# A change to a kernel

A Trainium2 kernel in raw Bass. Each change is traced through the code before it is run; then its result is given, and at the end why.

## The inputs

The reference program's inputs, by name, type and shape:

~~~text
x: float32 [4, 48, 256, 256]
L0_conv_qkv_w: float32 [144, 48, 1, 1]
L0_conv_dw_w: float32 [144, 1, 3, 3]
L0_conv_proj_w: float32 [48, 48, 1, 1]
L0_conv_temperature: float32 [1, 1, 1]
L1_conv_down_w: float32 [48, 48, 5]
L1_conv_down_b: float32 [48]
L1_conv_right_w: float32 [48, 48, 5]
L1_conv_right_b: float32 [48]
L1_conv_left_w: float32 [48, 48, 5]
L1_conv_left_b: float32 [48]
L2_conv_w_hidden: float32 [288, 48, 1, 1]
L2_conv_b_hidden: float32 [288]
L2_conv_w_dw: float32 [288, 1, 3, 3]
L2_conv_b_dw: float32 [288]
L2_conv_gamma: float32 [96]
L2_conv_beta: float32 [96]
L2_conv_w_out: float32 [48, 96, 1, 1]
L2_conv_b_out: float32 [48]
L3_conv_w_in: float32 [288, 48]
L3_conv_w_dw: float32 [288, 1, 3, 3]
L3_conv_fft_mask: float32 [288, 1, 1, 8, 5]
L3_conv_w_out: float32 [48, 144]
~~~

## The kernel

This version passes the check below. Parts that the changes do not touch are left out, as marked.

~~~python
from contextlib import ExitStack
import numpy as np
import concourse.bass as bass
from concourse import mybir
from concourse.alu_op_type import AluOpType as ALU
F32 = mybir.dt.float32
ACT = mybir.ActivationFunctionType
AX = mybir.AxisListType
B, C, H, W = 4, 48, 256, 256
PH, PW = H + 2, W + 2
PH3 = 266
GROUP_EPS = 1e-5
R = 8
NBLK = H // R
HI = 64
PP = HI + C
# ... lines 17 to 19 left out
HW2 = W // 2
WB = 16
WBLK = W // WB
# ... lines 23 to 33 left out
    for row in (2, 0):
# ... lines 35 to 52 left out
def shape_constants():
# ... lines 54 to 73 left out
    row = np.zeros((128, 2), np.float32)
    row[:, 0] = 1
    row[C, 0], row[C, 1] = 0, 1
# ... lines 77 to 231 left out
def stage_setup(nc, D, S):
    C3 = 3 * C
    TAPS = 9
    SLOT = 3
    GROUPS = -(-PPOS // SLOT)
    with nc.cleanup_on_exit(), ExitStack() as ctx:
        def sb(name, shape):
            return ctx.enter_context(nc.sbuf_tensor(f"l3w_{name}", shape, F32))
        def sem(name):
            return nc.alloc_semaphore(f"l3w_{name}")
# ... lines 242 to 246 left out
        consts, scaled, stored, zeroed, cleared = (sem(n) for n in ("consts", "scaled", "stored", "zeroed", "cleared"))
# ... lines 248 to 281 left out
        def _(act):
# ... lines 283 to 290 left out
            for name, last in (("x1", PH - H - 1), ("x3", PH3 - H - 1)):
                flat = D[name].rearrange("b c h w -> (b c) h w")
                for k in range(2):
                    part = flat[k * C2:(k + 1) * C2]
# ... lines 295 to 305 left out
        def _(pe):
            pe.wait_ge(scaled, 3)
            for g in range(0, GROUPS, 2):
# ... lines 309 to 311 left out
                for slot in range(SLOT):
                    todo = [terms(pos) if pos < PPOS else [] for pos in ((g + part) * SLOT + slot for part in range(2))]
                    for i in range(max(len(todo[0]), len(todo[1]))):
                        for half in range(2):
                            for part in range(2):
                                if i < len(todo[part]):
                                    t, q = todo[part][i]
                                    rows = slice(part * 64, (part + 1) * 64)
# ... lines 320 to 325 left out
def spread_moments(nc, pe, t, mom_ready, n, spread):
    pe.wait_ge(mom_ready, n)
    rows = t["mom"].shape[0]
    nc.tensor.matmul(t["ps"][:, 0:2 * B], t["sel"][0:rows, :], t["mom"][:].rearrange("p t b -> p (t b)"),
                     start=True, stop=True).then_inc(spread, 1)
# ... lines 331 to 339 left out
def norm_of_groups(nc, dve, S, t, spread, chain, rooted):
    gn, ch, var = S["gn"], t["ch"], t["var"]
    dve.wait_ge(spread, 1)
    nc.vector.tensor_copy(ch[:].rearrange("p t b -> p (t b)"), t["ps"][:, 0:2 * B]).then_inc(chain, 1)
# ... lines 344 to 357 left out
def stage_l0_attention(nc, D, S):
    O = 2 * C
    C1 = C + 1
    BUF, PASSES = 4, NBLK // 4
    ODD = HI
    LAST = ODD + C1
# ... lines 364 to 366 left out
    NCH = 25
    with nc.cleanup_on_exit(), ExitStack() as ctx:
        def sb(name, shape):
            return ctx.enter_context(nc.sbuf_tensor(f"l0a_{name}", shape, F32))
        def pb(name):
            return ctx.enter_context(nc.psum_tensor(f"l0a_{name}", [128, 512], F32))
        def sem(name):
            return nc.alloc_semaphore(f"l0a_{name}")
        x = sb("x", [128, BUF, R, 6, C1])
        xc, xk = sb("xc", [128, B, 2, 2, 3, C1]), sb("xk", [4, B, 5, C1])
        first, others = sb("first", [9, O]), sb("others", [9, TERMS, O])
# ... lines 378 to 388 left out
        sc, e, at = sb("sc", [C, C]), sb("e", [C, C]), sb("at", [C, O])
# ... lines 390 to 393 left out
        loaded = [sem(f"loaded{k}") for k in range(BUF)]
# ... lines 395 to 397 left out
        p_turned, turned, exped, mixed = (sem(n) for n in ("p_turned", "turned", "exped", "mixed"))
# ... lines 399 to 401 left out
        def width(c):
# ... lines 403 to 420 left out
        def _(pe):
# ... lines 422 to 429 left out
            def line(k, y, dy, o, lo, begin, end):
                ks, ys = ((k * R + y - dy) // R) % BUF, (y - dy) % R
                e0, n = (2, 3) if dy == 0 else (0, 5)
                for odd in range(2):
                    last = nc.tensor.matmul(o[odd * ODD:odd * ODD + C1, lo:lo + n * C1], x[:, ks, ys, 2 + odd, :],
                                            x[:, k, y, e0 + odd:e0 + odd + n, :].rearrange("p e c -> p (e c)"),
                                            start=begin, stop=end, skip_group_check=True)
                return last
            def lines(turn_of_k, k, y, top, bottom):
                if y == 0:
                    pe.wait_ge(loaded[k], turn_of_k * 16 + 16)
                row = y if top else R
# ... lines 442 to 556 left out
        def _(dve):
# ... lines 558 to 569 left out
            gn = S["gn"]
# ... lines 571 to 648 left out
    nc.vector.scalar_tensor_tensor(out=lb[:], in0=e[1][:], scalar=S["gn"][0:C + 1, bass.ds(b, 1), 1],
                                   in1=tmp[:], op0=ALU.mult, op1=ALU.add).then_inc(lb_ready, 1)
def stage_l0_apply(nc, D, S, NB):
    O = HI + C
    K = HI + C + 1
    TAPS = 9
    WIN = R + 2
    BUF = 4
# ... lines 657 to 660 left out
    with nc.cleanup_on_exit(), ExitStack() as ctx:
        def sb(name, shape):
            return ctx.enter_context(nc.sbuf_tensor(f"l0b_{name}", shape, F32))
        def pb(name):
            return ctx.enter_context(nc.psum_tensor(f"l0b_{name}", [128, 512], F32))
        def sem(name):
            return nc.alloc_semaphore(f"l0b_{name}")
# ... lines 668 to 684 left out
        loaded = [sem(f"loaded{k}") for k in range(BUF)]
        copied, copying, cleared, mixing = sem("copied"), sem("copying"), sem("cleared"), sem("mixing")
        stored = [sem(f"stored{k}") for k in range(2)]
# ... lines 688 to 690 left out
        def rows(part, k, first):
            return x[part, k, :].rearrange("p (r w) -> p r w", w=PW)[:, first:first + 3:2, :]
        @block.sync
        def _(sp):
# ... lines 695 to 699 left out
            for b in range(NB):
                with sp.Fori(0, NBLK // BUF) as i:
                    for k in range(BUF):
                        sp.wait_ge(added, i * (2 * BUF) + ((b * NBLK + k) * 2 + 2))
                        src = D["x_in"][b:b + 1, :, bass.ds(i * (BUF * R) + k * R, WIN), :]
# ... lines 705 to 743 left out
        def _(pe):
            for b in range(NB):
# ... lines 746 to 753 left out
                with pe.Fori(0, NBLK // BUF) as i:
                    for k in range(BUF):
                        pe.wait_ge(copied, i * BUF + (b * NBLK + k + 1))
                        for n in range(2):
                            pe.wait_ge(added, i * (2 * BUF) + ((b * NBLK + k) * 2 + n + AHEAD - 1))
                            pe.sem_inc(mixing, 1)
                            for step in range(5):
                                for rt, h in ORDER[n]:
                                    first, end = LIMIT[n, rt, h]
                                    t = first + step
                                    if t < end:
                                        part = slice(rt * HI, rt * HI + C + 1)
# ... lines 766 to 773 left out
        def _(dve):
            nc.vector.memset(w[:], 0.0)
            nc.vector.memset(out[:], 0.0).then_inc(bordered, 1)
            dve.sem_inc(added, AHEAD)
            for k in range(2):
                dve.sem_inc(stored[k], 32)
                dve.sem_inc(stored_b[k], 32)
# ... lines 781 to 783 left out
            for b in range(NB):
# ... lines 785 to 795 left out
                with dve.Fori(0, NBLK // BUF) as i:
                    for k in range(BUF):
                        kk = k % 2
                        for n in range(2):
                            group = i * (2 * BUF) + ((b * NBLK + k) * 2 + n)
                            if n == 0:
                                dve.wait_ge(stored[kk], i * 64 + (b * (NBLK // 2) + k // 2 + 1) * 32)
                                dve.wait_ge(blocked, i * (2 * BUF) + (b * NBLK + k) * 2)
                            place = out[:, kk, 2 * n:2 * n + 2, 1:W + 1]
                            dve.wait_ge(conv_done[0], i * (4 * BUF) + ((b * NBLK + k) * 2 + n) * 2 + 2)
                            nc.vector.tensor_tensor(
                                place, bank[2 * n][0:O, :].rearrange("p (r w) -> p r w", r=2),
                                rows(slice(0, O), k, 4 * n + 1)[:, :, 1:W + 1],
                                ALU.add).then_inc(halved, 1)
                            dve.wait_ge(conv_done[1], i * (4 * BUF) + ((b * NBLK + k) * 2 + n) * 2 + 2)
                            dve.wait_ge(halved, group + 1)
                            nc.vector.tensor_tensor(
                                place, bank[2 * n + 1][0:O, :].rearrange("p (r w) -> p r w", r=2), place,
                                ALU.add).then_inc(added, 1)
                        dve.wait_ge(added, i * (2 * BUF) + (AHEAD + (b * NBLK + k + 1) * 2))
                        dve.sem_inc(counting, 1)
# ... lines 817 to 823 left out
def stage_l1_vertical(nc, D, S):
    CH, NCH, SL = 16, H // 16, 4
    GI = B // 2
    LAST = H - 1
    STEPS = 2 * LAST
    TAPS, HALO = 5, 2
    RH = CH // 2
    PART = HW2 + HALO
    with nc.cleanup_on_exit(), ExitStack() as ctx:
        def sb(name, shape):
# ... lines 834 to 850 stand in the diff
        product = [sem("product0"), sem("product1")]
        state = [sem("state0"), sem("state1")]
        block = ctx.enter_context(nc.Block())
        def side(h):
            return slice(h * HI, h * HI + C)
        def up_step(h):
# ... lines 857 to 872 stand in the diff
            def load_x(c, pace):
# ... lines 874 to 893 stand in the diff
                    here = tile[side(h), c % SL, g]
                    yield here.rearrange("p r w -> p (r w)") if tile is whole else here.rearrange("p r i w -> p (r i w)"), \
# ... lines 896 to 902 stand in the diff
                            pace(4 * g + 2 * h + t)
                            sp.dma_start(there, here).then_inc(saved[c % SL], 16)
            def load_down(c, pace):
# ... lines 906 to 912 stand in the diff
                            pace(4 * g + 2 * h + t)
# ... lines 914 to 921 stand in the diff
                    sp.dma_start(dst.rearrange("c n q v u -> c (n q) (v u)"),
                                 turn_w[side(i % 2), k, i // 2].rearrange("p n q v u -> p (n q) (v u)"))\
                      .then_inc(stored[k], 16)
                    pace(2 * i + 1)
                    for h in range(2):
                        dst = D["up"][i, 0, :, h * (WBLK // 2):(h + 1) * (WBLK // 2), :, c * RH:(c + 1) * RH, :]
                        sp.dma_start(dst.rearrange("c n q v u -> c (n q) (v u)"),
                                     turn_p[side(h), k, i // 2, i % 2].rearrange("p n q v u -> p (n q) (v u)"))\
                          .then_inc(stored[k], 16)
            def going_down(c, half):
                return lambda m: sp.wait_ge(state[1], max(c * CH + half * RH + m, 1))
            def going_up(c, half):
                return lambda m: sp.wait_ge(state[1], up_step(c * CH + CH - 1 - half * RH - m))
            def at_once(m):
                pass
            load_x(0, at_once)
            sp.dma_start(w[:], D["l1_down"]).then_inc(consts, 16)
            sp.dma_start(bias[:], D["l1_down_b"]).then_inc(consts, 16)
# ... lines 940 to 946 stand in the diff
                    save_down(c - 1, going_down(c, 0))
# ... lines 948 to 1050 stand in the diff
            nc.vector.memset(gn_p[:], 0.0)
# ... lines 1052 to 1061 stand in the diff
                for g in range(2):
                    if n <= LAST and (at % CH == 0 or n == 1):
# ... lines 1064 to 1076 stand in the diff
    GI = B // 2
    V = H // 2
    LAST = W - 1
    STEPS = 2 * LAST
    with nc.cleanup_on_exit(), ExitStack() as ctx:
        def sb(name, shape):
            return ctx.enter_context(nc.sbuf_tensor(f"l1h_{name}", shape, F32))
        def sem(name):
            return nc.alloc_semaphore(f"l1h_{name}")
        Y = sb("columns", [C2, SL, B, V * WB])
        Z = sb("blocks", [C2, 2, B, V * WB])
        ring = sb("ring", [C2, 2, DEEP, GI, V + 2])
        w, bias = sb("w", [C2, 2, 3, C2]), sb("bias", [C2, 2])
        ps = [ctx.enter_context(nc.psum_tensor(f"l1h_ps{g}", [128, 512], F32)) for g in range(2)]
        unused = ctx.enter_context(nc.psum_tensor("l1h_unused", [128, V * WB], F32))
        sums, counted = sb("sums", [C2, 2, B, WBLK]), sem("counted")
        norm = {n: sb(n, shape) for n, shape in (("sel", [128, 128]), ("mom", [C2, 2, B]), ("ch", [128, 2, B]),
                                                 ("var", [128, B]), ("root", [128, B]))}
        norm["ps"] = ctx.enter_context(nc.psum_tensor("l1h_norm", [128, 512], F32))
        aggregated, mom_ready, spread_, normed, rooted = (
            sem(n) for n in ("aggregated", "mom_ready", "spread_", "normed", "rooted"))
        consts, bordered, first = sem("consts"), sem("bordered"), sem("first")
# ... lines 1099 to 1102 left out
        product = [sem("product0"), sem("product1")]
        state = [sem("state0"), sem("state1")]
# ... lines 1105 to 1107 left out
        def left_step(x):
            return 2 * LAST - x
# ... lines 1110 to 1124 left out
        def _(sp):
            sp.dma_start(w[:].rearrange("p a s m -> p (a s m)"), D["l1_w"].rearrange("p a s m -> p (a s m)"))\
              .then_inc(consts, 16)
            sp.dma_start(bias[:], D["l1_b"]).then_inc(consts, 16)
            sp.dma_start(norm["sel"][0:C2], D["k_sel2"]).then_inc(consts, 16)
            def load_up(c):
                if c >= SL:
                    for g in range(2):
                        sp.wait_ge(state[g], (c - SL) * WB + WB - 1)
# ... lines 1134 to 1142 left out
            def load_right(c):
                k = left_slot(c)
                sp.wait_ge(z_stored[c % 2], 64 * (c // 2 + 1))
                if c < WBLK - 1 - SL:
                    sp.wait_ge(y_stored[k], 64 * ((WBLK - 1 - SL - c) // SL + 1))
                    sp.wait_ge(counted, 2 * B * (WBLK - c - SL))
# ... lines 1149 to 1151 left out
                else:
                    for g in range(2):
                        sp.wait_ge(state[g], LAST if c == WBLK - 3 else (c + 1) * WB - 1)
# ... lines 1155 to 1289 left out
def stage_l2(nc, D, S):
# ... lines 1291 to 1293 left out
    RP = R // 2
# ... lines 1295 to 1301 left out
    NR, NX = 3, 3
    with nc.cleanup_on_exit(), ExitStack() as ctx:
        def sb(name, shape):
            return ctx.enter_context(nc.sbuf_tensor(f"l2_{name}", shape, F32))
        def pb(name):
            return ctx.enter_context(nc.psum_tensor(f"l2_{name}", [128, 512], F32))
        def sem(name):
            return nc.alloc_semaphore(f"l2_{name}")
# ... lines 1310 to 1344 left out
        loaded = [sem(f"loaded{k}") for k in range(NR)]
# ... lines 1346 to 1355 left out
        stored = [sem(f"stored{k}") for k in range(2)]
# ... lines 1357 to 1410 left out
        def _(sp):
# ... lines 1412 to 1422 left out
            def load(n):
# ... lines 1424 to 1429 left out
                for s, first in ((1, 0), (0, 1)):
                    src = D["x2"][b:b + 1, :, s, :, bass.ds(blk * RP + first, RP + 1), :]
# ... lines 1432 to 1492 left out
        def _(pe):
# ... lines 1494 to 1503 left out
            def filters(p, b, g):
# ... lines 1505 to 1519 left out
                for i in (0, 3):
                    rows = slice(i // 3 * HI, i // 3 * HI + 58)
# ... lines 1522 to 1582 left out
        def _(act):
# ... lines 1584 to 1604 left out
            def normalise(q, g):
                act.wait_ge(shift_out, 2 * q + g + 1)
                act.wait_ge(t_out, 2 * q + g + 7)
                for m in range(4):
                    last = nc.scalar.activation(y[:, g, m, :], iv[:, m * C2:(m + 1) * C2], ACT.Identity,
                                                scale=rsd[:, g, m:m + 1], bias=shift[:, g, m:m + 1])
# ... lines 1611 to 1659 left out
                last = nc.vector.scalar_tensor_tensor(out=lb[:, b, :], in0=e2[:], scalar=S["gn"][0:C + 1, b, 1:2],
                                                      in1=tmp[:, b, :], op0=ALU.mult, op1=ALU.add)
# ... lines 1662 to 1783 left out
def stage_l3(nc, D, S):
# ... lines 1785 to 1787 left out
    CH = C // 2
# ... lines 1789 to 1804 left out
    with nc.cleanup_on_exit(), ExitStack() as ctx:
        def sb(name, shape):
            return ctx.enter_context(nc.sbuf_tensor(f"l3_{name}", shape, F32))
        def pb(name):
            return ctx.enter_context(nc.psum_tensor(f"l3_{name}", [128, 512], F32))
        def sem(name):
            return nc.alloc_semaphore(f"l3_{name}")
# ... lines 1812 to 1827 left out
        x_loaded, res_loaded, stored = sem("x_loaded"), sem("res_loaded"), sem("stored")
        a_done, a_out, b_done, b_out = sem("a_done"), sem("a_out"), sem("b_done"), sem("b_out")
        e_done, e_out = [sem("e_done0"), sem("e_done1")], [sem("e_out0"), sem("e_out1")]
        f_done, f_out = [sem("f_done0"), sem("f_done1")], sem("f_out")
# ... lines 1832 to 1839 left out
        def turned(u, i):
# ... lines 1841 to 1858 left out
        def _(sp):
# ... lines 1860 to 1862 left out
            def load_x(q, ty, n, first):
                if not first:
                    sp.wait_ge(a_done, n * AB - (AB - YR))
                    sp.wait_ge(b_done, n * AB - (AB - YR))
                for s in range(2):
                    at = B * NBLK if isinstance(ty, int) and ty == BANDS - 1 else ty + (q + 2 * s) * NBLK
                    src = D["x3p"][bass.ds(at + 2, 1)]
                    sp.dma_start(x[s * HI:s * HI + C].rearrange("p t x -> p (t x)"), src.rearrange("a c n -> (a c) n"))\
                      .then_inc(x_loaded, 16)
                    sp.dma_start(x[s * HI + C:s * HI + C + 1].rearrange("p t x -> p (t x)"), D["k_ones3"][bass.ds(ty, 1), :])\
                      .then_inc(x_loaded, 16)
            def store(n):
                sp.wait_ge(f_out, n * 4)
                for side in range(2):
                    sp.dma_start(D["out"][n - 1, side], out[side * HI:side * HI + C].rearrange("p s k n -> p (s k n)"))\
                      .then_inc(stored, 16)
            def load_residual(q, ty, n, first):
                if not first:
                    sp.wait_ge(stored, n * 32)
                for s in range(2):
                    for p in range(4):
                        src = D["x3"][q + 2 * s, :, ty * 8 + 2 * p:ty * 8 + 2 * p + 2, 1:W + 1]
# ... lines 1885 to 1897 left out
            sp.wait_ge(stored, 2 * BANDS * 32)
        @block.tensor
        def _(pe):
            def channels(q, n, first):
                pe.wait_ge(x_loaded, n * 64 + 64)
                for g, size in enumerate(SIZES):
                    if not first and g == 0:
                        for k, count in enumerate(turned_up_to(n * 3 - 2, TG - 1)):
                            pe.wait_ge(e_out[k], count)
                        if n > 1:
                            pe.wait_ge(f_out, (n - 1) * 4)
# ... lines 1909 to 1911 left out
                    pe.sem_inc(mixing, 1)
                    for t in range(size):
                        tx = STARTS[g] + t
                        for s, bank in enumerate(slots[MIX_SLOTS[g % 4]]):
                            k = slice(s * HI, s * HI + C + 1)
# ... lines 1917 to 1922 left out
            def convolve(n, j):
                for g, size in enumerate(CSIZES):
# ... lines 1925 to 1934 left out
                    for i in range(size):
                        for part in range(2):
                            c = (2 * j + part) * CH + CSTARTS[g] + i
                            for half, done in ((0, a_done), (1, b_done)):
                                bank = slots[CONV_SLOTS[g]][half]
                                k = slice(half * 64, (half + 1) * 64)
                                last = nc.tensor.matmul(bank[part * 64:(part + 1) * 64, i * PPOS:(i + 1) * PPOS], y[k, c, :],
                                                        d[k, c, :], start=True, stop=True, skip_group_check=True)
                                if i == size - 1 and part == 1:
                                    last.then_inc(done, 1)
            def transpose(n, j, first):
                u = n * 3 + j
                pe.wait_ge(a_out, n * AB + (YR + (j + 1) * COMP))
                pe.wait_ge(b_out, n * AB + (YR + (j + 1) * COMP))
# ... lines 1949 to 1955 stand in the diff
                    elif u > 0 and i < 2:
                        k, count = turned(u - 1, (12, 9)[i])
                        pe.wait_ge(e_out[k], count)
                    elif u > 0:
                        k, count = turned(u - 1, (10, 11)[i - 2])
                        pe.wait_ge(e_out[k], count)
                    if j == 2 and i < 4 and n < 2 * BANDS - 1:
                        pe.wait_ge((a_out, b_out)[i % 2], (n + 1) * AB + YR - 2)
                    for q in range(TS * i, min(TS * i + TS, TILES)):
                        at = (q - TS * i) * 128
                        last = nc.tensor.transpose(e[i % 4][0:LANES, at:at + 128], flat[:, q * 128:q * 128 + LANES],
                                                   S["k_ident"][:])
                    last.then_inc(e_done[turned(u, i)[0]], 1)
            def project(n, part):
                for k in range(2):
                    pe.wait_ge(e_out[k], min(n * 3 + part, 2 * BANDS * 3) * E[k])
                pe.wait_ge(gate_out, n * 12 + (2 * part - 2))
                if part == 1:
                    pe.wait_ge(f_out, n * 4 - 2)
                for j in range(3):
                    for side in range(2):
                        for s in range(2):
                            k = slice(s * HI, s * HI + C)
                            last = nc.tensor.matmul(e[2 + s][side * HI:side * HI + C, :], wout[k, j, :],
                                                    flat_piece(n - 1, j, 2 * part + side)[k], start=(j == 0), stop=(j == 2),
                                                    skip_group_check=True)
                            if j == 2 and side == 1:
# ... lines 1983 to 2003 left out
        def read_y(eng, copy, s, n, first, done, other, ready, between):
            for g, size in enumerate(SIZES):
                if g == 0 and not first:
                    eng.wait_ge(other, n * AB)
                eng.wait_ge(done, n * AB + (g + 1))
                bank = slots[MIX_SLOTS[g % 4]][s]
                m0 = s * TX + STARTS[g]
                copy(y[:, :, m0:m0 + size], bank[:, 0:size * C3].rearrange("p (t c) -> p c t", c=C3)).then_inc(ready, 1)
                between(g)
        def read_turn(eng, copy, half, n, j, g, done, ready):
            at = n * AB + YR + j * COMP + g
            eng.wait_ge(done, at + 1)
# ... lines 2016 to 2018 left out
        def read_spread(eng, copy, n, j, i):
            u = n * 3 + j
            tiles = slice(TS * i, min(TS * i + TS, TILES))
            if u > 0:
                eng.wait_ge(gate_out, u * 4 - 4 + pieces_of(i))
                if tiles.stop > 40:
                    eng.wait_ge(saved, u)
            k, count = turned(u, i)
            eng.wait_ge(e_done[k], count)
# ... lines 2028 to 2034 left out
        def _(act):
            def copy(o, i):
                return nc.scalar.activation(o, i, ACT.Copy)
# ... lines 2038 to 2072 left out
        def _(dve):
# ... lines 2074 to 2080 left out
                    last = nc.vector.tensor_copy(lt[:, q, s * HI + C:s * HI + C + 1], S["gn"][0:C, b, 1:2])
# ... lines 2082 to 2102 left out
            def residual(n, part, s):
                dve.wait_ge(f_done[s], n * 2 + (part - 1))
# ... lines 2105 to 2107 left out
                nc.vector.tensor_tensor(o, e[2 + s][0:LANES, :].rearrange("p (x m) -> p m x", x=8), o, ALU.add)\
                    .then_inc(f_out, 1)
# ... lines 2110 to 2136 left out
            for part in range(2):
                for s in range(2):
                    residual(2 * BANDS, part, s)
        @block.gpsimd
        def _(pool):
            def join(pairs):
                s = spread[:, pairs]
                nc.gpsimd.tensor_tensor(s[:, :, 8, :, 0:TX - 1], s[:, :, 8, :, 0:TX - 1], s[:, :, 0, :, 1:TX], ALU.add)\
                    .then_inc(joined, 1)
                nc.gpsimd.tensor_tensor(s[:, :, 1, :, 1:TX], s[:, :, 1, :, 1:TX], s[:, :, 9, :, 0:TX - 1], ALU.add)\
                    .then_inc(joined, 1)
            def slab(q, ty, n, first, last):
                for j in range(3):
# ... lines 2150 to 2152 left out
                    join(slice(0, 2))
                    pool.wait_ge(joined, u * 4 + 2)
                    if ty == 0:
                        pool.sem_inc(added, 1)
                    else:
                        pool.wait_ge(saved, u - 2)
                        nc.gpsimd.tensor_tensor(inner(0), inner(0), strip[:, j], ALU.add).then_inc(added, 1)
                    for k in range(2):
                        pool.wait_ge(e_out[k], (u + 1) * E[k])
                    join(slice(2, PAIRS))
                    pool.wait_ge(joined, u * 4 + 4)
                    pool.wait_ge(added, u + 1)
                    pool.wait_ge(gate_out, u * 4 + 4)
                    pool.sem_inc(saving, 1)
                    nc.gpsimd.tensor_copy(strip[:, j], inner(4)).then_inc(saved, 1)
# ... lines 2168 to 2174 stand in the diff
        S = {n: ctx.enter_context(nc.sbuf_tensor(n, shape, F32)) for n, shape in (
            ("k_onesrow", [128, 2]), ("k_ident", [128, 128]),
            ("gn", [128, B, 2]), ("gn1", [128, B]),
            ("mt", [C, B * C]))}
        stage_setup(nc, D, S)
        if "A" in stages:
            stage_l0_attention(nc, D, S)
        if "B" in stages:
            stage_l0_apply(nc, D, S, NB)
        if "1" in stages:
            stage_l1_vertical(nc, D, S)
# ... lines 2186 to 2190 left out
def by_image(blocks):
    v = blocks.reshape(2, NBLK + 1, 2, C, 2, 2, 2, W).transpose(6, 0, 3, 1, 5, 2, 4, 7).reshape(B, C, (NBLK + 1) * R, W)
    return np.ascontiguousarray(v[:, :, 1:H + 1, :])
def kernel(**inputs):
# ... lines 2195 to 2198 left out
    D = {n: nc.dram_tensor(n + "_dram", a.shape, F32, kind="ExternalInput").ap() for n, a in arrays.items()}
    for n, shape in SCRATCH.items():
        D[n] = nc.dram_tensor(n + "_dram", shape, F32, kind="Internal").ap()
    D["out"] = nc.dram_tensor("out_dram", OUTS["out"], F32, kind="ExternalOutput").ap()
# ... lines 2203 to 2205 left out
~~~

## The check

Each version is built for the chip and then run in the instruction-level simulator with its race detector on. The run must end, and the outputs must be finite and agree with the reference within bounds. A version can fail by a data race, a semaphore race, a deadlock, NaN or inf, wrong values, a read of memory that it has not written, or a refusal by the build. The simulator fills memory that was never written with NaN and refuses most reads of bytes that still belong to an earlier tile.

## Change 1, to the kernel above

~~~diff
--- before.py
+++ after.py
@@ -834,17 +834,22 @@
             return ctx.enter_context(nc.sbuf_tensor(f"l1v_{name}", shape, F32))
         def sem(name):
             return nc.alloc_semaphore(f"l1v_{name}")
-        whole = sb("whole", [PP, SL, GI, RH, W + 2 * HALO])
-        parted = sb("parted", [PP, SL, GI, RH, 2, PART + 2 * HALO])
+        whole = sb("whole", [PP, SL, GI, RH, W])
+        parted = sb("parted", [PP, SL, GI, RH, 2, PART])
         turn_w = sb("turn_w", [PP, 2, GI, WBLK, 2, RH, WB // 2])
         turn_p = sb("turn_p", [PP, 2, GI, 2, WBLK // 2, 2, RH, WB // 2])
         keep = sb("keep", [PP, GI, 2, PART])
+        ring_w = sb("ring_w", [PP, GI, 2, W + 2 * HALO])
+        ring_p = sb("ring_p", [PP, GI, 2, 2, PART + 2 * HALO])
         w, bias = sb("w", [PP, TAPS, C]), sb("bias", [PP, 1])
         gn_w, gn_p = sb("gn_w", [PP, GI, 2]), sb("gn_p", [PP, B, 2])
         ps = [ctx.enter_context(nc.psum_tensor(f"l1v_ps{g}", [128, 2, 512], F32)) for g in range(2)]
         consts, blank, kept = sem("consts"), sem("blank"), sem("kept")
-        cleared_w, cleared_p = sem("cleared_w"), sem("cleared_p")
-        filled, turned, turned_low = sem("filled"), sem("turned"), sem("turned_low")
+        cleared_w, cleared_p, cleared_r = sem("cleared_w"), sem("cleared_p"), sem("cleared_r")
+        turning, turning_1, stepping = sem("turning"), sem("turning_1"), sem("stepping")
+        filled = sem("filled")
+        turned = [sem("turned0"), sem("turned1")]
+        copied = [sem("copied0"), sem("copied1")]
         loaded = [sem(f"loaded{k}") for k in range(SL)]
         saved = [sem(f"saved{k}") for k in range(SL)]
         stored = [sem(f"stored{k}") for k in range(2)]
@@ -857,16 +862,24 @@
             return 2 * LAST - h
         def place(n):
             return n if n <= LAST else 2 * LAST - n - 1
-        def source(n):
-            return n - 1 if n <= LAST else 2 * LAST - n
+        def ring(g, m, part=slice(0, PP)):
+            if m % 2 == 0:
+                return ring_w[part, g, m // 2 % 2, :]
+            return ring_p[part, g, m // 2 % 2, :, :]
+        def ring_line(g, m):
+            if m % 2 == 0:
+                return ring(g, m)[:, HALO:HALO + W].rearrange("p (r u) -> p r u", r=2)
+            return ring(g, m)[:, :, HALO:HALO + PART]
+        def of_phase(n):
+            return (n - 1) % LAST + 1
         def loads(c, up):
             return 192 * 4 + 128 * ((NCH - 5 - c) // SL + 1) if up else 192 * (c // SL + 1)
         def line(g, at):
             if at < 0:
                 return keep[:, g]
             if at % 2 == 0:
-                return whole[:, at // CH % SL, g, at % CH // 2, HALO:HALO + W].rearrange("p (r u) -> p r u", r=2)
-            return parted[:, at // CH % SL, g, at % CH // 2, :, HALO:HALO + PART]
+                return whole[:, at // CH % SL, g, at % CH // 2, :].rearrange("p (r u) -> p r u", r=2)
+            return parted[:, at // CH % SL, g, at % CH // 2, :, :]
         @block.sync
         def _(sp):
             sp.wait_ge(blank, 1)
@@ -874,20 +887,18 @@
                 k = c % SL
                 if c >= SL:
                     sp.wait_ge(saved[k], 128 * (c // SL))
-                    for g in range(2):
-                        sp.wait_ge(product[g], 4 * (c - SL + 1) * CH)
                 else:
                     sp.wait_ge(cleared_w, c + 1)
                     sp.wait_ge(cleared_p, c + 1)
                 for i in range(B):
                     rows = D["x1"][i, :, c * CH + 1:(c + 1) * CH + 1, :].rearrange("c (r t) w -> c t r w", t=2)
                     pace(2 * i)
-                    sp.dma_start(whole[side(i % 2), k, i // 2, :, HALO:HALO + W], rows[:, 0, :, 1:W + 1])\
+                    sp.dma_start(whole[side(i % 2), k, i // 2, :, :], rows[:, 0, :, 1:W + 1])\
                       .then_inc(loaded[k], 16)
                     pace(2 * i + 1)
                     for h in range(2):
                         first = 1 + h * (W - PART)
-                        sp.dma_start(parted[side(h), k, i // 2, :, i % 2, HALO:HALO + PART], rows[:, 1, :, first:first + PART])\
+                        sp.dma_start(parted[side(h), k, i // 2, :, i % 2, :], rows[:, 1, :, first:first + PART])\
                           .then_inc(loaded[k], 16)
             def both(c, g, h):
                 for tile, kept_in in ((whole, D["down_w"]), (parted, D["down_p"])):
@@ -896,7 +907,7 @@
                         kept_in[h, :, c, g, :]
             def save_down(c, pace):
                 for g in range(2):
-                    sp.wait_ge(state[g], c * CH + CH - 1)
+                    sp.wait_ge(copied[g], c * CH + CH - 1)
                 for g in range(2):
                     for h in range(2):
                         for t, (here, there) in enumerate(both(c, g, h)):
@@ -906,7 +917,7 @@
                 k = c % SL
                 sp.wait_ge(saved[k], 128 * (c // SL + 1))
                 for g in range(2):
-                    sp.wait_ge(product[g], 4 * up_step((c + SL) * CH))
+                    sp.wait_ge(turned[g], 10 * (NCH - SL - c))
                 for g in range(2):
                     for h in range(2):
                         for t, (here, there) in enumerate(both(c, g, h)):
@@ -914,8 +925,8 @@
                             sp.dma_start(here, there).then_inc(loaded[k], 16)
             def store_up(c, pace):
                 k = c % 2
-                sp.wait_ge(turned, 12 * (NCH - c))
-                sp.wait_ge(turned_low, 8 * (NCH - c))
+                for g in range(2):
+                    sp.wait_ge(turned[g], 10 * (NCH - c))
                 for i in range(B):
                     pace(2 * i)
                     dst = D["up"][i, 1, :, :, :, c * RH:(c + 1) * RH, :]
@@ -940,7 +951,7 @@
             for h in range(2):
                 sp.dma_start(gn_w[side(h)], S["gn"][0:C, h:B:2, :]).then_inc(consts, 16)
                 sp.dma_start(gn_p[side(h)], S["gn"][0:C]).then_inc(consts, 16)
-            load_x(1, going_down(0, 0))
+            load_x(1, at_once)
             load_x(2, going_down(0, 1))
             for c in range(1, NCH):
                 if c - 1 < NCH - SL:
@@ -948,103 +959,130 @@
                 if c + 2 < NCH:
                     load_x(c + 2, going_down(c, 1))
             for c in range(NCH - 2, -1, -1):
-                store_up(c + 1, going_up(c, 0))
-                if c + 1 >= SL:
-                    load_down(c + 1 - SL, going_up(c, 1))
+                if c + 2 < NCH and c + 2 >= SL:
+                    load_down(c + 2 - SL, going_up(c, 0))
+                store_up(c + 1, going_up(c, 1))
             store_up(0, at_once)
             for k in range(2):
                 sp.wait_ge(stored[k], 192 * (NCH // 2))
         def rows_of_parted(c):
-            yield parted[:, c % SL, :, 0:RH - 1, :, :], HALO, slice(1, RH)
+            yield parted[:, c % SL, :, 0:RH - 1, :, :], slice(1, RH)
             if c > 0:
-                yield parted[:, (c - 1) % SL, :, RH - 1:RH, :, :], HALO, slice(0, 1)
+                yield parted[:, (c - 1) % SL, :, RH - 1:RH, :, :], slice(0, 1)
             else:
-                yield keep[:].rearrange("p g (o i) w -> p g o i w", o=1), 0, slice(0, 1)
-        def turn_parted(copy, c, h, g, i, q):
-            for rows, margin, into in rows_of_parted(c):
-                first = margin + 2 * h
-                src = rows[side(h), g, :, i, first:first + HW2].rearrange("p v (n u q) -> p q n v u", n=WBLK // 2, q=2)
+                yield keep[:].rearrange("p g (o i) w -> p g o i w", o=1), slice(0, 1)
+        def turn_whole(copy, c, g, q):
+            src = whole[:, c % SL, g].rearrange("p v (n u q) -> p q n v u", n=WBLK, q=2)
+            copy(turn_w[:, c % 2, g, :, q], src[:, q]).then_inc(turned[g], 1)
+        def turn_parted(copy, c, g, h, i, q):
+            for rows, into in rows_of_parted(c):
+                src = rows[side(h), g, :, i, 2 * h:2 * h + HW2].rearrange("p v (n u q) -> p q n v u", n=WBLK // 2, q=2)
                 last = copy(turn_p[side(h), c % 2, g, i, :, q, into, :], src[:, q])
-            return last
+            last.then_inc(turned[g], 1)
+        def turn_part(eng, copy, c, g, m):
+            if m == 0 and c < NCH - 2:
+                eng.wait_ge(stored[c % 2], 192 * ((NCH - 1 - c) // 2))
+            if m < 2:
+                turn_whole(copy, c, g, m)
+            elif m < 10:
+                turn_parted(copy, c, g, (m - 2) // 4, (m - 2) // 2 % 2, m % 2)
+        def copy_line(eng, copy, g, n):
+            at = place(n)
+            eng.wait_ge(state[g], n + 1)
+            copy(line(g, at), ring_line(g, of_phase(n))).then_inc(copied[g], 1)
+        def copy_up(eng, copy, g):
+            for n in range(LAST + 1, STEPS + 1):
+                h = up_step(n)
+                copy_line(eng, copy, g, n)
+                c, m = h // CH + 1, CH - 1 - h % CH
+                if c < NCH and m > 0:
+                    turn_part(eng, copy, c, g, m - 1)
+            eng.wait_ge(copied[g], STEPS)
+            for m in range(10):
+                turn_part(eng, copy, 0, g, m)
         @block.scalar
         def _(act):
             def copy(o, i):
                 return nc.scalar.activation(o, i, ACT.Copy)
+            def fill(c, m):
+                g, i = m // 3, m % 3 - 1
+                if m == 0:
+                    act.wait_ge(loaded[c % SL], loads(c, False))
+                if i < 0:
+                    x, gn = whole[:, c % SL, g], gn_w[:, g, :]
+                else:
+                    x, gn = parted[:, c % SL, g, :, i, :], gn_p[:, g * GI + i, :]
+                nc.scalar.activation(x, x, ACT.Identity, scale=gn[:, 0:1], bias=gn[:, 1:2]).then_inc(filled, 1)
             act.wait_ge(consts, 96)
-            for c in range(NCH):
-                act.wait_ge(loaded[c % SL], loads(c, False))
-                for g in range(2):
-                    x = whole[:, c % SL, g, :, HALO:HALO + W]
-                    nc.scalar.activation(x, x, ACT.Identity, scale=gn_w[:, g, 0:1], bias=gn_w[:, g, 1:2]).then_inc(filled, 1)
-                    for i in range(2):
-                        x = parted[:, c % SL, g, :, i, HALO:HALO + PART]
-                        at = g * GI + i
-                        nc.scalar.activation(x, x, ACT.Identity, scale=gn_p[:, at, 0:1], bias=gn_p[:, at, 1:2])\
-                            .then_inc(filled, 1)
+            act.wait_ge(cleared_r, 2)
+            for m in range(6):
+                fill(0, m)
+                if m % 3 == 0:
+                    act.wait_ge(filled, m + 1)
+                    copy(ring_line(m // 3, 0), line(m // 3, 0)).then_inc(state[m // 3], 1)
+            for n in range(1, LAST + 1):
+                copy_line(act, copy, 0, n)
+                if n // CH + 1 < NCH and 5 <= n % CH < 11:
+                    fill(n // CH + 1, n % CH - 5)
             for g in range(2):
-                act.wait_ge(state[g], LAST)
+                act.wait_ge(state[g], LAST + 1)
                 for h in range(2):
                     at = HALO + 2 * h
-                    copy(whole[side(h), SL - 1, g, RH - 1, HALO + h * HW2:HALO + (h + 1) * HW2],
-                         parted[side(h), SL - 1, g, RH - 1, h, at:at + HW2]).then_inc(kept, 1)
-                copy(keep[:, g], parted[:, SL - 1, g, RH - 1, :, HALO:HALO + PART]).then_inc(kept, 1)
-            for c in range(NCH - 1, -1, -1):
-                if c < NCH - 2:
-                    act.wait_ge(stored[c % 2], 192 * ((NCH - 1 - c) // 2))
-                for g in range(2):
-                    act.wait_ge(state[g], up_step(c * CH))
-                    for q in range(2):
-                        src = whole[:, c % SL, g, :, HALO:HALO + W].rearrange("p v (n u q) -> p q n v u", n=WBLK, q=2)
-                        copy(turn_w[:, c % 2, g, :, q], src[:, q]).then_inc(turned, 1)
-                    for i in range(2):
-                        for q in range(2):
-                            turn_parted(copy, c, 0, g, i, q).then_inc(turned, 1)
+                    copy(ring_w[side(h), g, 0, HALO + h * HW2:HALO + (h + 1) * HW2],
+                         ring_p[side(h), g, 1, h, at:at + HW2]).then_inc(kept, 1)
+                copy(keep[:, g], ring_line(g, LAST)).then_inc(kept, 1)
+            act.wait_ge(kept, 10)
+            act.wait_ge(copied[0], LAST)
+            copy(line(0, LAST - 1), ring_line(0, 0)).then_inc(turning, 1)
+            act.wait_ge(turning, 1)
+            copy_up(act, copy, 0)
         @block.gpsimd
         def _(pool):
+            nc.gpsimd.memset(ring_p[:], 0.0).then_inc(cleared_r, 1)
             for k in range(SL):
                 nc.gpsimd.memset(parted[:, k], 0.0).then_inc(cleared_p, 1)
+            for n in range(1, LAST + 1):
+                copy_line(pool, nc.gpsimd.tensor_copy, 1, n)
             for g in range(2):
-                pool.wait_ge(state[g], LAST)
+                pool.wait_ge(state[g], LAST + 1)
                 for h in range(2):
                     at = HALO + 2 * h
-                    nc.gpsimd.tensor_copy(whole[side(1 - h), SL - 1, g, RH - 1, HALO + h * HW2:HALO + (h + 1) * HW2],
-                                          parted[side(h), SL - 1, g, RH - 1, 1 - h, at:at + HW2]).then_inc(kept, 1)
-            for c in range(NCH - 1, -1, -1):
-                if c < NCH - 2:
-                    pool.wait_ge(stored[c % 2], 192 * ((NCH - 1 - c) // 2))
-                for g in range(2):
-                    pool.wait_ge(state[g], up_step(c * CH))
-                    for i in range(2):
-                        for q in range(2):
-                            turn_parted(nc.gpsimd.tensor_copy, c, 1, g, i, q).then_inc(turned_low, 1)
+                    nc.gpsimd.tensor_copy(ring_w[side(1 - h), g, 0, HALO + h * HW2:HALO + (h + 1) * HW2],
+                                          ring_p[side(h), g, 1, 1 - h, at:at + HW2]).then_inc(kept, 1)
+            pool.wait_ge(kept, 10)
+            pool.wait_ge(copied[1], LAST)
+            nc.gpsimd.tensor_copy(line(1, LAST - 1), ring_line(1, 0)).then_inc(turning_1, 1)
+            pool.wait_ge(turning_1, 1)
+            copy_up(pool, nc.gpsimd.tensor_copy, 1)
         @block.tensor
         def _(pe):
             pe.wait_ge(consts, 96)
             pe.wait_ge(blank, 2)
-            for n in range(1, STEPS + 1):
-                at = source(n)
-                k, row = at // CH % SL, at % CH // 2
+            def step(m, rows_there):
                 for g in range(2):
-                    if n == 1:
-                        pe.wait_ge(filled, 3 * g + 1)
-                    elif n == LAST + 1:
-                        pe.wait_ge(state[g], n - 1)
-                        pe.wait_ge(kept, 10)
-                    else:
-                        pe.wait_ge(state[g], n - 1)
+                    pe.wait_ge(state[g], rows_there)
+                    pe.sem_inc(stepping, 1)
                     for t in range(TAPS):
                         for r in range(2):
                             for c in range(2):
-                                if at % 2 == 0:
+                                if m % 2 == 0:
                                     first = t + c * (W - PART)
-                                    x, width = whole[side(r), k, g, row, first:first + PART], PART
+                                    x, width = ring(g, m, side(r))[:, first:first + PART], PART
                                 else:
                                     first = t + 2 * r
-                                    x, width = parted[side(r), k, g, row, c, first:first + HW2], HW2
+                                    x, width = ring(g, m, side(r))[:, c, first:first + HW2], HW2
                                 last = nc.tensor.matmul(ps[g][side(c), r, 0:width], w[side(r), t, :], x,
                                                         start=(t == 0), stop=(t == TAPS - 1), skip_group_check=True)
                                 if t == TAPS - 1:
                                     last.then_inc(product[g], 1)
+            for phase in range(2):
+                if phase == 1:
+                    pe.wait_ge(kept, 10)
+                with pe.Fori(0, LAST // 4) as i:
+                    for m in range(4):
+                        step(m, i * 4 + (phase * LAST + m + 1))
+                for m in range(LAST // 4 * 4, LAST):
+                    step(m, phase * LAST + m + 1)
         @block.vector
         def _(dve):
             nc.vector.memset(gn_w[:], 0.0)
@@ -1052,10 +1090,12 @@
             for g in range(2):
                 last = nc.vector.memset(ps[g][32:HI, :, 0:PART], 0.0)
             last.then_inc(blank, 1)
+            nc.vector.memset(ring_w[:], 0.0).then_inc(cleared_r, 1)
             for k in range(SL):
                 nc.vector.memset(whole[:, k], 0.0).then_inc(cleared_w, 1)
             dve.wait_ge(blank, 1)
             dve.sem_inc(blank, 1)
+            dve.wait_ge(cleared_r, 2)
             dve.wait_ge(consts, 96)
             for n in range(1, STEPS + 1):
                 at = place(n)
@@ -1064,13 +1104,17 @@
                         dve.wait_ge(filled, 6 * (at // CH) + 3 * (g + 1))
                     elif n > LAST and at >= 0 and at % CH == CH - 1 and at // CH < NCH - SL:
                         dve.wait_ge(loaded[at // CH % SL], loads(at // CH, True))
-                    elif at < 0:
+                    elif at < 0 or n == LAST + 1:
                         dve.wait_ge(kept, 10)
-                    x = line(g, at)
+                    if n > LAST:
+                        dve.wait_ge(copied[g], n - 4 if n > LAST + 4 else LAST)
+                    elif n > 4:
+                        dve.wait_ge(copied[g], n - 4)
                     dve.wait_ge(product[g], 4 * n)
                     nc.vector.scalar_tensor_tensor(
-                        out=x, in0=ps[g][0:PP, :, 0:(HW2 if at >= 0 and at % 2 == 0 else PART)], scalar=bias[:, 0:1],
-                        in1=x, op0=ALU.add, op1=ALU.add).then_inc(state[g], 1)
+                        out=ring_line(g, of_phase(n)),
+                        in0=ps[g][0:PP, :, 0:(HW2 if of_phase(n) % 2 == 0 else PART)], scalar=bias[:, 0:1],
+                        in1=line(g, at), op0=ALU.add, op1=ALU.add).then_inc(state[g], 1)
 def stage_l1_horizontal(nc, D, S):
     SL, BATCH, DEEP = 3, 8, 16
     NBATCH = W // BATCH
@@ -1949,7 +1993,7 @@
                 flat = turn[:].rearrange("p t c -> p (t c)")
                 for i in range(TG):
                     if j < 2 and i in (2, 3) and not first:
-                        pe.wait_ge(f_out, n * 4 - 2 + 2 * j)
+                        pe.wait_ge(f_out, n * 4 - 2 + 2 * j - (i == 2))
                     if i >= 4:
                         k, count = turned(u, i - 4)
                         pe.wait_ge(e_out[k], count)
@@ -2168,7 +2212,7 @@
             slabs(slab)
 OUTS = {"out": (2 * (NBLK + 1), 2, C, R * W)}
 SCRATCH = {"x1": (B, C, PH, PW), "x2": (B, WBLK, 2, C, H // 2 + 2, WB), "x3": (B, C, PH3, PW), "x3p": (B * NBLK + 3, C, R * W), "l3d": (128, 3 * C, PPOS),
-           "x1b": (B, WBLK, 2, C, H // 2, WB), "down_w": (2, C, H // 16, 2, 8 * (W + 4)), "down_p": (2, C, H // 16, 2, 8 * (W + 12)),
+           "x1b": (B, WBLK, 2, C, H // 2, WB), "down_w": (2, C, H // 16, 2, 8 * W), "down_p": (2, C, H // 16, 2, 8 * (W + 4)),
            "up": (B, 2, C, WBLK, 2, H // 2, WB // 2), "right": (B, WBLK, 2, C, H // 2, WB)}
 def build_program(nc, D, NB=B, stages="0A B1 2 3"):
     with ExitStack() as ctx:
~~~

### Trace

1. Hunks in order.
   - Buffers: `whole` and `parted` lose their halos. New are `ring_w [PP,GI,2,260]`, `ring_p [PP,GI,2,2,134]`, and the semaphores `cleared_r`, `turning`, `turning_1`, `stepping`, `copied[2]`, `turned[2]`.
   - Index helpers: `ring`, `ring_line` and `of_phase` replace `source`; `line` drops the margins.
   - Sync: `load_x` loses its `product` waits, `save_down` waits on `copied`, `load_down` and `store_up` wait on `turned`, and their calls are reordered.
   - Scalar: fills become interleaved. Scalar copies group 0 ring lines to `whole`/`parted`, turns rows, and makes half of the `kept` copies. Pool copies and turns for group 1 and makes the other `kept` copies.
   - Tensor: a `Fori` over four ring slots. Vector: reads `line`, writes the ring, with `copied` waits.
   - Last hunks: an `f_out` wait in `stage_l3` is loosened by one for i == 2, and two scratch shapes shrink.

2. Space. `whole` is 4·2·8·256·4 = 65536 bytes, `parted` 4·2·8·2·130·4 = 66560, `turn_w` and `turn_p` 32768 each, `keep` 2080, `ring_w` 4160, `ring_p` 4288. The small tensors `w`, `bias`, `gn_w`, `gn_p` take 960+4+16+32, and `S` takes 8+512+32+16+768 = 1336. The sum is 210508 against about 212992 (the Trainium skill's SBUF page gives about 208 KiB usable). It fits by about 2.4 KB, before any padding.

3. Do the step counts meet? LAST = 255. Scalar gives `state[g]` its first 1; each vector step n adds 1, so step n leaves n+1. The tensor step m of a phase waits `phase * LAST + m + 1`, which is n. The loop runs 63·4 = 252 trips, then m = 252, 253, 254. Each step adds 4 to `product[g]`, matching `4 * n`. `copied[g]` reaches 255, then 510, matching `STEPS`. No count is short.

4. Parity. For n = 256, `place` is 253 (odd) and `of_phase` is 1 (odd). For n = 510, `place` is -1 (`keep`, PART wide) and `of_phase` is 255. Widths of `in0`, `in1` and `out` agree. The scalar_tensor_tensor has one PSUM input, and pool copies touch SBUF only.

5. Who writes ring bytes first? Both rings are memset and scalar and vector wait `cleared_r >= 2`, so the halos are zero. Line 0 is copied by scalar after `filled`. No unwritten read appears.

6. Sync loads. `load_down` of chunk c replaces chunk c+4 and waits `10 * (NCH - SL - c)`, which is every turn of chunks 15 down to c+4. The row of chunk c+4 needed by chunk c+5 was turned earlier. `load_x` over chunk c-4 waits `saved`, whose stores followed `copied`; tensor no longer reads these tiles. The fill for chunk c+1 comes at n%16 = 5, and its load paces on states already reached. No cycle is visible.

7. Ring reuse, first phase. Slot order is w0, p0, w1, p1 by m % 4. Vector step n overwrites line n-4 after `dve.wait_ge(copied[g], n - 4)`: step 5 waits 1, step 128 waits 124, step 255 waits 251. So state 256 proves only that copies through line 251 have finished.

8. Question: is w0 free when the `kept` copies write it? Line 252 (252 % 4 = 0) lies in w0. For group 0, scalar reads it in `copy_line(act, copy, 0, 252)`. Pool writes `ring_w[side(1 - h), g, 0, ...]` for g = 0 after only `pool.wait_ge(state[g], LAST + 1)`. By step 7 that carries `copied[0] >= 251`, not 252. Pool's earlier instructions concern group 1 copies, and `copied[0]` is waited on nowhere by pool. Scalar's later `kept` increments do not precede pool's write. So the scalar read of `ring_w[:, 0, 0]` and pool's write to the same bytes have no ordering path. Mirrored for g = 1: scalar writes `ring_w[side(h), 1, 0]` against pool's `copy_line` 252, with `state[1] >= 256` carrying only `copied[1] >= 251`. The Trainium skill's architecture page says engines run independently and order only through semaphores. This suspicion does not close.

9. Does the turn to phase two repair or repeat this? The turned row in w0 is read by `copy(line(0, LAST - 1), ring_line(0, 0))`, then `turning`. Vector step 259 has `of_phase` 4, slot w0, so it overwrites that row. Its wait is `n - 4 if n > LAST + 4 else LAST`; 259 is not above 259, so it waits 255. The turning copy comes after copy 255 and adds nothing to `copied`. The tensor path to step 259 needs `kept >= 10` and states, neither after the turning copy. `copied >= 256`, which would imply it through `act.wait_ge(turning, 1)`, is first asked at step 260. A second unordered write after read, for each group (pool's `turning_1` copy likewise).

10. Same-engine reads of freshly copied rows: `turn_part` 0 of chunk c runs at n = 512-16c; row 16c was copied at n = 509-16c, and the state proves copies through 508-16c. This is thin, with three copies in between on the same queue; steps 8 and 9 do not depend on it.

11. `p1` holds line 255 and is read by the `kept` copies. Step 258 overwrites it, but vector waited `kept >= 10` at step 256. This one closes. `keep` and the final turns wait `copied[g] >= STEPS`, so they close too.

12. `stage_l3`: the residual of side 0 gives 4n-3 and that of side 1 gives 4n-2 for bank e[3]. The new wait for i == 2 (e[2]) asks 4n-3, which suits side 0 if side 0 comes first. The last loop printed has that order; the main vector loop is left out.

13. Weighing. Values are likely right in practice, since a tensor step is much longer than a line copy, so neither overlap need happen in time. Yet two cross-engine pairs on `ring_w` slot 0 have no semaphore path: the `kept` writes against the copy of line 252, met first, and vector step 259 against the turning copy. The forecast is a data race report; the remaining chance of a pass rests on a detector that looks only at actual overlap.

Verdict before the run: it fails with a data race (chance of passing: 24 in 100).

### Result

The version failed with a data race.

~~~text
RaceCondition: Single-core race (core 0)
WRITE(l1v_ring_w) without proper synchronization with prior op READ(l1v_ring_w) which is Activation instruction #1195, but this WRITE is only synchronized with Activation instructions through #1194.
Prior Instruction I-9290 : ACT Activation wait:S[l1v_state0]>=253 out=[dt.float32@l1v_whole_set+13824:[[16384, 112], [1, 256]]] in=[dt.float32@l1v_ring_w_set+2:[[1040, 112], [1, 256]], 0, 1, 0] func=ActivationFunctionType.Copy  update:S[l1v_copied0]++1
Current Instruction I-9298 : ACT Activation wait:S[l1v_state0]>=256 out=[dt.float32@l1v_ring_w_set+2:[[1040, 48], [1, 128]]] in=[dt.float32@l1v_ring_p_set+270:[[1072, 48], [1, 128]], 0, 1, 0] func=ActivationFunctionType.Copy  update:S[l1v_kept]++1
~~~

## Trying a fix

Both instructions in the message are on Activation. The prior READ waits for `state0` >= 253: it is `copy_line(act, copy, 0, 252)`, reading slot 0 of `ring_w`. The current WRITE waits for 256: the `kept` copy on 48 partitions into that slot. Vector step 255 waited only for `copied[0]` >= 251, so state 256 proves #1194, copy 251, not #1195; queue order does not count. Step 8 named the Pool partner of this pair. The change put the kept rows into a ring still being copied out. Both engines need `copied[g]` >= 255 before these writes. The same slip stands twice more: vector step 259 must wait for the turning copy, and part 0 of a turn reads row 16c, copied at 509-16c, while state proves only 508-16c.

~~~diff
--- before.py
+++ after.py
@@ -981,4 +981,6 @@
             last.then_inc(turned[g], 1)
         def turn_part(eng, copy, c, g, m):
+            if m == 0:
+                eng.wait_ge(copied[g], up_step(c * CH))
             if m == 0 and c < NCH - 2:
                 eng.wait_ge(stored[c % 2], 192 * ((NCH - 1 - c) // 2))
@@ -1027,4 +1029,5 @@
             for g in range(2):
                 act.wait_ge(state[g], LAST + 1)
+                act.wait_ge(copied[g], LAST)
                 for h in range(2):
                     at = HALO + 2 * h
@@ -1046,4 +1049,5 @@
             for g in range(2):
                 pool.wait_ge(state[g], LAST + 1)
+                pool.wait_ge(copied[g], LAST)
                 for h in range(2):
                     at = HALO + 2 * h
@@ -1109,4 +1113,6 @@
                     if n > LAST:
                         dve.wait_ge(copied[g], n - 4 if n > LAST + 4 else LAST)
+                        if n == LAST + 4:
+                            dve.wait_ge((turning, turning_1)[g], 1)
                     elif n > 4:
                         dve.wait_ge(copied[g], n - 4)
~~~

Waiting for 255 covers copy 252 on both engines. Each engine has issued its 255 copies before that wait, so no cycle forms. The turning copies need nothing from vector step 259, and a turn of chunk c asks for 510-16c after copy 512-16c is issued. No space is added. The remaining risk is a further same-engine pair or the loosened `f_out` wait, partly behind left-out lines; a pass is more likely than not. Chance of passing: 77 in 100.

The patched version failed with a data race.

~~~text
RaceCondition: Serialization hazard (Pool instruction with Q7 core 4 writing SBUF partitions 64-79 then Pool instruction with Q7 core 0 writing SBUF partitions 64-79): the earlier instruction is Pool instruction #393 and engine Pool is only synchronized with Pool instructions through #389 when the current instruction issues; two Q7 cores both reading, or both writing, the same 16 SBUF partitions at the same time can corrupt data and hang the Pool engine (seen on trn2 hardware). Make the Pool engine wait for the earlier instruction's completion before it issues the current one.
Earlier instruction:
I-10656 :  PL TensorCopy wait:S[l1v_state1]>=256 out=[dt.float32@l1v_parted_set+16380:[[16640, 112], [1, 260]]] in=[dt.float32@l1v_ring_p_set+806:[[1072, 112], [134, 2], [1, 130]]]  update:S[l1v_copied1]++1
Current instruction:
[cut]
~~~

### A second try, on top of the first

The reported race on `ring_w` is gone, and a Pool core hazard that it hid now shows. The earlier instruction, #393, is `copy_line` 255 of group 1: 112 partitions from 0, so core 4 writes 64-79. The current one is cut, likely the g = 0, h = 0 `kept` copy on `side(1)`, where core 0 writes 64-79. The first try waited there only for `copied[0]`; #389 is copy 251. The change gave Pool full-height copies beside copies on `side(1)`. The same slip recurs in `turn_part`: parts 6 to 9 start at 64 between full copies. Pool must have `copied[1]` >= 255 before any `kept` copy, and each such part must wait for the latest copy and earlier turns, and be complete before the next copy.

~~~diff
--- before.py
+++ after.py
@@ -988,5 +988,10 @@
                 turn_whole(copy, c, g, m)
             elif m < 10:
+                if m >= 6:
+                    eng.wait_ge(copied[g], min(up_step(c * CH) + 2 + m, STEPS))
+                    eng.wait_ge(turned[g], 10 * (NCH - 1 - c) + m)
                 turn_parted(copy, c, g, (m - 2) // 4, (m - 2) // 2 % 2, m % 2)
+                if m >= 6:
+                    eng.wait_ge(turned[g], 10 * (NCH - 1 - c) + m + 1)
         def copy_line(eng, copy, g, n):
             at = place(n)
@@ -1050,4 +1055,5 @@
                 pool.wait_ge(state[g], LAST + 1)
                 pool.wait_ge(copied[g], LAST)
+                pool.wait_ge(copied[1], LAST)
                 for h in range(2):
                     at = HALO + 2 * h
~~~

Part m of chunk c runs just after copy 512-16c+m, the number the new wait asks for, capped at 510 for chunk 0. Each part adds one to `turned[g]`, so the counts before and after it are 10(15-c)+m and one more, all from the waiting engine's own issued work; no deadlock follows. Parts below 6 start at partition 0 like the full copies. What remains is a fault in later stages, such as the `f_out` wait. Chance of passing: 83 in 100.

The patched version passed the check.

The run confirms that with these waits no fault is reported; it tested no hunk alone, so the waits for step 259 and row 16c are not proven needed. Nothing was run on a chip. The patch cures both reported faults and keeps the rings. It adds more order than needed: `turn_part` serves both engines, so Scalar too waits around parts 6 to 9, though the core hazard is Pool's. The first try says that both engines need `copied[g]` >= 255; for slot 0 of `ring_w` alone, a count of 252 would do.

## Why change 1 failed

A compute write must be ordered after the last compute read of its bytes, also on one engine: by the first message, queue order does not count between these two Activation copies. Before the change there was no ring; the `kept` copies wrote row 254 of `whole`, whose last write (vector step 254) and last read (the matmuls of step 255) both come before the state that `state[g]` >= `LAST` proves.

The second run adds a rule of Pool: cores are counted from the operand's start partition, so two instructions with different starts can put two cores on the same 16 partitions, and if both read or both write them, the later must wait for the earlier's completion. Before the change Pool's copies covered 48 partitions each, cores 0 to 2, with no full-height copy among them.

On a chip the named pair is doubtful: the Trainium skill calls ScalarE's queue strict FIFO, and three copies lie between. It shows no stale result for such a write after read. Pool's write against ACT's copy 252 has no semaphore path either, and the skill calls unsynchronised access by independent engines a real hazard; harm is not run.

The trace in hindsight. The forecast was right. Step 7 decided it, and it holds. Step 8 applied it to Pool against ACT and, mirrored, ACT against Pool, and passed over ACT's own write, the reported pair. Step 13 is false where it ranks among "two cross-engine pairs" the one "met first": the first reported was ACT against ACT. Step 1 is loose in giving Scalar half of the `kept` copies: it makes six of the ten, Pool four. Step 3's 252 are steps, run in 63 trips of four. The other recounted numbers hold, 210508 bytes included.

No step looked at Pool's cores, which the second run reported. No run reported either cross-engine pair. The patched version orders step 8's pairs by `copied` waits and step 9's by `dve.wait_ge((turning, turning_1)[g], 1)` at n = 259. Step 10 stops at "thin" where its own counts show that no semaphore orders the read of row 16c after its copy; `eng.wait_ge(copied[g], up_step(c * CH))` now does. Step 12 rested partly on the left-out vector loop.

To carry over. When a buffer is reused, and above all when it gets an extra writer or reader outside its regular step loop, work out which earlier accesses the later one's waits really prove, and check this also for accesses on its own engine. On Pool, also compare the start partitions of the operands of instructions that no wait orders.
